# A change to a kernel

A Trainium2 kernel in raw Bass. Each change is traced through the code before it is run; then its result is given, and at the end why.

## The inputs

From the reference program:

~~~python
kernel_name = 'mk_gnn_resnorm_d4_gnn_r8_3fb17f'
~~~

The reference program's inputs, by name, type and shape:

~~~text
x: float32 [6250, 64]
src: int32 [206250]
dst: int32 [206250]
edge_attr_64: float32 [206250, 64]
L0_gnn_M_W: float32 [64, 128]
L0_gnn_M_b: float32 [64]
L0_gnn_U_W: float32 [64, 128]
L0_gnn_U_b: float32 [64]
L1_gnn_W1: float32 [64, 32]
L1_gnn_b1: float32 [32]
L1_gnn_W2: float32 [32, 64]
L1_gnn_b2: float32 [64]
L2_gnn_W_node: float32 [64, 64]
L2_gnn_W_edge: float32 [64, 64]
L2_gnn_attn_query: float32 [4, 16]
L2_gnn_attn_key: float32 [4, 16]
L2_gnn_attn_edge: float32 [4, 16]
L2_gnn_bias: float32 [64]
L3_gnn_W1: float32 [64, 64]
L3_gnn_b1: float32 [64]
L3_gnn_gamma1: float32 [64]
L3_gnn_beta1: float32 [64]
L3_gnn_W2: float32 [64, 64]
L3_gnn_b2: float32 [64]
L3_gnn_gamma2: float32 [64]
L3_gnn_beta2: float32 [64]
~~~

## The kernel

This version passes the check below. Parts that the changes do not touch are left out, as marked.

~~~python
import concourse.bass as bass
from concourse import mybir
from contextlib import ExitStack
F32 = mybir.dt.float32
BF16 = mybir.dt.bfloat16
F16 = mybir.dt.float16
F8 = mybir.dt.float8e4
I32 = mybir.dt.int32
ALU = mybir.AluOpType
ACT = mybir.ActivationFunctionType
AX = mybir.AxisListType.X
P = 125
D = 64
HEADS = 4
# ... lines 15 to 20 stand in the diff
PAIRS = U // 2
EPS = 1e-5
WIN = 5
STEP = 25
WIN_EDGES = 2 * P
WINS = P // WIN
PEAK = 16384.0
MAX_COUNT = 15
ABUFS = 5
HIST_CHUNKS = 21
FIRST_BLOCK = 24
FLAG_AT = 0.5
HC = 10
HSTEPS = 8
AW = HD + 1
ROW2 = HEADS * AW
def gnn_kernel(nc, a, out):
    N, E = a["x"].shape[0], a["src"].shape[0]
    B, J = N // P, E // P
    CHUNKS = J // U
    WGROUPS = N // (WIN * P)
    ITER = CHUNKS // BUFS
    ABLOCKS = CHUNKS - FIRST_BLOCK
    assert ABLOCKS >= B and HIST_CHUNKS % BUFS == 0 and FIRST_BLOCK % BUFS == 0 and HIST_CHUNKS * HSTEPS * HC >= J and WINS * WIN == P
    assert B * P == N and J * P == E and CHUNKS * U == J and ITER * BUFS == CHUNKS
    ctx = ExitStack()
    with ctx:
# ... lines 48 to 50 left out
        def S(name):
            if name not in sems:
                sems[name] = ctx.enter_context(nc.semaphore(name))
            return sems[name]
        def dram(name, shape):
            return nc.dram_tensor(name, shape, F32, kind="Internal").ap()
        adjacency = nc.dram_tensor("adjacency", [ABLOCKS, P, B * P // 2], BF16, kind="Internal").ap()
        SEGS = P // STEP
        WROWS = E // P * SEGS + 2 * SEGS
        FILLERS = (WROWS // SEGS + 1) * P - STEP - E
        assert SEGS * STEP == P and FILLERS % SEGS == 0
        records = dram("records", [E + FILLERS, 2])
        wide_records = dram("wide_records", [WROWS, 2 * P])
        start_node = nc.dram_tensor("start_node", [N, 1], I32, kind="Internal").ap()
        tables = [dram(f"table{r}", [N, w]) for r, w in enumerate((D, 32, 32, ROW2, D, D))]
        sums = [dram(f"sums{r}", [E, w]) for r, w in enumerate((D, 32, 32, ROW2 + HEADS, D, D))]
        query_table = dram("query_table", [N, HEADS])
        query_start = dram("query_start", [E + N, HEADS])
        srcI = sb("srcI", [P, J + BUFS * U], I32)
        keep = sb("keep", [P, J])
        edge_logit = sb("edge_logit", [P, J, HEADS])
        big = sb("big", [P, J * HEADS])
        spare = sb("spare", [128, N])
        cross_sel = spare[0:P, :]
        X = sb("X", [P, B, D])
        Tflat = sb("Tflat", [P, B * (D + 2 * HEADS)])
        Zflat = sb("Zflat", [P, B * (ROW2 + HEADS)])
        tmpf = sb("tmpf", [P, B * (ROW2 + HEADS + 1)])
        idx = [sb(f"idx{k}", [P, U], I32) for k in range(BUFS)]
        gath_all = sb("gath_all", [P, BUFS * U * ROW2])
        gath = [gath_all[:, k * U * ROW2:(k + 1) * U * ROW2] for k in range(BUFS)]
        keepc = sb("keepc", [P, U])
        factor = sb("factor", [P, ROW2 * (U + 1)])
        values = sb("values", [P, ROW2 * (U + 1)])
# ... lines 85 to 98 stand in the diff
        WU = sb("WU", [128, D])
        WN = sb("WN", [128, 2 * (D + 2 * HEADS)])
        W11 = sb("W11", [128, D])
        W12 = sb("W12", [128, 128])
        W31 = sb("W31", [128, 128])
        W32 = sb("W32", [128, 128])
        w_edge2, w_node2, wtmp = prep[:, 384:384 + D], prep[:, 448:448 + D], prep[:, 512:512 + D]
        attn = prep[:, 576:576 + 3 * D].rearrange("p (m n) -> p m n", m=3)
        bias = sb("bias", [P, 11, D])
# ... lines 108 to 112 left out
        endI = sb("endI", [P, B], I32)
        startnI = sb("startnI", [P, B], I32)
        startI = sb("startI", [P, B], I32)
        firstI = sb("firstI", [P, 2], I32)
        nextI = sb("nextI", [P, 2], I32)
        edge_ends = sb("edge_ends", [P, 4])
# ... lines 119 to 122 left out
        winI = sb("winI", [P, 2, WGROUPS], I32)
        keys_all = sb("keys_all", [P, BUFS * WINS * 4])
        keys_of = [keys_all[:, k * WINS * 4:(k + 1) * WINS * 4].rearrange("p (w c) -> p w c", w=WINS) for k in range(BUFS)]
# ... lines 126 to 128 left out
        flagI = sb("flagI", [P, 1], I32)
# ... lines 130 to 141 left out
        hotP, hotB = [], []
        for n in range(2):
            hotP.append(big[:, o:o + HC * P // 2].bitcast(BF16).rearrange("p (j n) -> p j n", j=HC))
            o += HC * P // 2
            hotB.append(big[:, o:o + HC * B // 2].bitcast(BF16).rearrange("p (j n) -> p j n", j=HC))
            o += HC * B // 2
        assert o <= J * HEADS and HC % 2 == 0 and HSTEPS % 2 == 0
        XZ = big[:, 0:B * 2 * D].rearrange("p (b f) -> p b f", b=B)
        query = big[:, :].rearrange("p (j h) -> p j h", h=HEADS)
        dstI = Zflat[:, 0:J].bitcast(I32)
        JH = HIST_CHUNKS * HSTEPS * HC
        dstF = Zflat[:, JH:JH + J]
        node_half = Zflat[:, 0:JH].bitcast(BF16)
        pnode, bnode = node_half[:, 0:JH], node_half[:, JH:2 * JH]
        RAW = 4 * P
        raw = [t[:, n * RAW:(n + 1) * RAW].rearrange("p (c j v) -> p c j v", c=2, j=P)
# ... lines 158 to 164 stand in the diff
        junk = tmpf[:, 0:AB4].bitcast(F8)[:, 0:B * P].rearrange("p (b d) -> p b d", b=B)
        WK = WIN * B + P
        HOTS = 8
        winhot = [Tflat[:, n * WK:(n + 1) * WK].bitcast(BF16) for n in range(HOTS + 1)]
        assert BUFS * AB4 <= N and (HOTS + 1) * WK <= B * (D + 2 * HEADS) and WINS % HOTS == 1
        abuf_space = [values[:, 0:AB4], factor[:, 0:AB4], runs[:, 0:AB4], gath_all[:, 0:AB4], gath_all[:, AB4:2 * AB4]]
# ... lines 171 to 173 left out
        PARTS = {D: 2, 32: 3}
# ... lines 175 to 177 left out
        ps = ctx.enter_context(nc.psum_tensor("ps", [128, 8, BANK], F32))
# ... lines 179 to 194 left out
        def units(src, kind):
            if kind == "pair":
                return [src[:, 2 * u:2 * u + 2, :].rearrange("p b f -> p (b f)") for u in range(B // 2)]
            return [src[:, u, :] for u in range(B)]
        T64, T32, T72 = v3(Tflat, D), v3(Tflat, 32), v3(Tflat, D + 2 * HEADS)
        tmp64 = v3(tmpf, D)
        LINEARS = {
            "message": (units(X, "pair"), WG, 128),
            "update": (units(XZ, "one"), WU, D),
            "gcn11": (units(X, "pair"), W11, D),
            "gcn12": (units(tmp64, "pair"), W12, 128),
            "attend": (units(X, "pair"), WN, 2 * (D + 2 * HEADS)),
            "gcn31": (units(tmp64, "pair"), W31, 128),
            "gcn32": (units(tmp64, "pair"), W32, 128),
        }
        ORDER = list(LINEARS)
        group_base, g0 = {}, 0
        for name in ORDER:
            group_base[name] = g0
            g0 += -(-len(LINEARS[name][0]) // GROUP)
        def groups(name):
            us = LINEARS[name][0]
# ... lines 217 to 223 stand in the diff
        def pair_bank(p):
            return 7 if p == PAIRS_W - 1 else 4 + p % 3
        block = ctx.enter_context(nc.Block())
        @block.sync
        def _(sp):
# ... lines 229 to 246 stand in the diff
                    (WN[lo:hi, 72 * h:72 * h + D], a["L2_gnn_W_node"]),
                    (W31[lo:hi, lo:hi], a["L3_gnn_W1"]),
                    (W32[lo:hi, lo:hi], a["L3_gnn_W2"]),
                    (w_edge2[lo:hi, :], a["L2_gnn_W_edge"]),
                    (w_node2[lo:hi, :], a["L2_gnn_W_node"]),
                ):
                    load(dst, src, "loaded_w")
                    n += 1
            load(srcU[:, :], a["L0_gnn_U_W"], "loaded_w")
# ... lines 256 to 266 stand in the diff
                 keys_of[0][0:FILLERS // SEGS, 0:SEGS, 0:2], "records")
            def store_table(r, src):
                sp.wait_ge(PS("table_ready", r), seq(r) + 1)
                sp.dma_start(tables[r].rearrange("(b p) f -> p b f", p=P), src).then_inc(PS("table", r), 16)
            def gcn_loads(r, src):
                with sp.If(dense[0] == 1):
                    sp.wait_ge(S("parts_ready"), seq(r) + 1)
                    with sp.Fori(0, B // ABUFS) as i:
                        for k in range(ABUFS):
                            sp.wait_ge(S("a_used"), i * ABUFS + (seq(r) * B + k + 1))
                            sp.dma_start(pairs_of_bytes(abuf_space[k]),
                                         adjacency[bass.ds(i * ABUFS + k, 1), :, :].rearrange("a p n -> (a p) n")).then_inc(S(f"a{k}"), 16)
                with sp.Else():
                    store_table(r, src)
            store_table(0, T64)
            sp.wait_ge(S("zeros_ready"), 1)
            query_flat = query_start[0:E, :].rearrange("(p j) h -> p (j h)", p=P)
            for lo, hi in ((0, N), (N, J * HEADS)):
                sp.dma_start(query_flat[:, lo:hi], spare[0:P, 0:hi - lo]).then_inc(S("query_zero"), 16)
            edges = a["edge_attr_64"].rearrange("(p j) f -> p j f", p=P)
            def load_edges(i, k):
                sp.wait_ge(S("xt_turned"), (i * BUFS + k) * 2 + 2)
                sp.dma_start(chunk3(xe[k % BUFS], D), edges[:, bass.ds(i * (BUFS * U) + k * U, U), :]).then_inc(S(f"xe{k % BUFS}"), 16)
            with sp.Fori(0, HIST_CHUNKS // BUFS) as i:
# ... lines 291 to 293 left out
            sp.wait_ge(S("starts_ready"), 1)
            sp.dma_start(start_node.rearrange("(b p) a -> p b a", p=P), startnI[:, :].unsqueeze(2), allow_slow_non_contiguous=True).then_inc(S("starts_put"), 16)
            sp.wait_ge(S("starts_put"), 16)
            sp.dma_start(winI[:, 0, :].unsqueeze(2), start_node.rearrange("(g p d) a -> p g (d a)", g=WGROUPS, p=P)[:, :, 0:1],
                         allow_slow_non_contiguous=True).then_inc(S("starts_back"), 16)
            with sp.Fori(HIST_CHUNKS // BUFS, ITER - 1) as i:
# ... lines 300 to 303 left out
            sp.wait_ge(S("xe0"), 16 * ITER)
            sp.sem_inc(S("xe0"), 16)
            sp.wait_ge(S("flag_ready"), 1)
# ... lines 307 to 309 left out
            sp.wait_ge(S("table_ready"), 2)
            sp.dma_start(tables[3].rearrange("(b p) f -> p b f", p=P), T72[:, :, 0:ROW2]).then_inc(S("table"), 16)
            sp.dma_start(query_table.rearrange("(b p) f -> p b f", p=P), T72[:, :, ROW2:ROW2 + HEADS]).then_inc(S("query_table"), 16)
            sp.wait_ge(S("query_put"), 16 * B)
            sp.dma_start(big[:, :], query_start[0:E, :].rearrange("(p j) h -> p (j h)", p=P)).then_inc(S("query_back"), 16)
            gcn_loads(4, T64)
            gcn_loads(5, T64)
            sp.wait_ge(S("result"), 1)
            sp.dma_start(out.rearrange("(b p) f -> p b f", p=P), X[:, :, :]).then_inc(S("out"), 16)
            sp.wait_ge(S("out"), 16)
        @block.gpsimd
        def _(g):
            g.memset(ident[:, :], 0.0).then_inc(S("pool_const"), 1)
            g.memset(ones[:, :], 1.0).then_inc(S("pool_const"), 1)
            g.iota(iotaP[:, :], pattern=[[1, P]], base=0, channel_multiplier=0, allow_small_or_imprecise_dtypes=True).then_inc(S("pool_const"), 1)
            g.iota(iotaB[:, :], pattern=[[1, B]], base=0, channel_multiplier=0, allow_small_or_imprecise_dtypes=True).then_inc(S("pool_const"), 1)
            g.iota(node_no[:, :], pattern=[[P, B]], base=0, channel_multiplier=1, allow_small_or_imprecise_dtypes=True).then_inc(S("pool_const"), 1)
            g.iota(iotaW[:, :], pattern=[[1, WIN * B]], base=0, channel_multiplier=0, allow_small_or_imprecise_dtypes=True).then_inc(S("pool_const"), 1)
            g.iota(win_off[:, :], pattern=[[WIN * B, P]], base=0, channel_multiplier=0, allow_small_or_imprecise_dtypes=True).then_inc(S("pool_const"), 1)
            g.memset(shift4[:, :], 0.0).then_inc(S("pool_const"), 1)
            g.wait_ge(S("pool_const"), 8)
            g.affine_select(out=ident[:, :], in_=ident[:, :], compare_op=ALU.not_equal, fill=1.0, base=0,
                            pattern=[[-1, 128]], channel_multiplier=1).then_inc(S("pool_const"), 1)
            g.affine_select(out=tri[:, :], in_=ones[:, :], compare_op=ALU.is_gt, fill=0.0, base=0,
                            pattern=[[1, P]], channel_multiplier=-1).then_inc(S("pool_const"), 1)
            g.affine_select(out=tri_incl[:, :], in_=ones[:, :], compare_op=ALU.is_ge, fill=0.0, base=0,
                            pattern=[[1, P]], channel_multiplier=-1).then_inc(S("pool_const"), 1)
            g.affine_select(out=shift4[:, :], in_=shift4[:, :], compare_op=ALU.not_equal, fill=1.0, base=1 - WIN,
                            pattern=[[-1, P]], channel_multiplier=1).then_inc(S("pool_const"), 1)
            def gather(dst, table, index, sem):
# ... lines 340 to 349 left out
            def gather_chunks(r, w, r0, lo, hi):
                with g.Fori(lo, hi) as i:
# ... lines 352 to 364 left out
            def node_gather(r):
# ... lines 366 to 368 left out
                g.wait_ge(PS("z_free", r), seq(r) + 1)
                for b in range(B):
                    gather(v3(Zflat, w)[:, b, :], sums[r], endI[:, b:b + 1], PS("nodes_gathered", r))
            for r in range(6):
                if r == 3:
# ... lines 374 to 377 left out
                                             in_=T72[:, b, ROW2:ROW2 + HEADS], in_offset=None).then_inc(S("query_put"), 16)
                    g.wait_ge(S("query_table"), 16)
                    gather(w0[:, :], query_table, firstI[:, 0:1], S("query_first"))
                if r in GCN_NO:
                    with g.If(dense == 0):
                        edge_pass(r)
# ... lines 384 to 394 stand in the diff
        def _(pe):
            def linear(name):
                _, w, ncol = LINEARS[name]
                gs, base = groups(name), group_base[name]
# ... lines 399 to 419 stand in the diff
                w = CORRW[r]
                per = min(8, BANK // w)
                pe.wait_ge(PS("cross_in", r), seq(r) + 1)
                for b in range(B):
                    last = pe.matmul(ps[0:P, b // per, (b % per) * w:(b % per + 1) * w], cross_sel[:, b * P:(b + 1) * P], rhs,
                                     start=True, stop=True)
                last.then_inc(PS("cross_out", r), 1)
            def gcn_products(r, rhs):
                w = PASSW[r]
                with pe.If(dense == 1):
                    pe.wait_ge(S("peak_in"), seq(r) + 1)
                    pe.matmul(ps[0:P, 7, 0:P], ones[:, :], tmpf[:, 0:P], start=True, stop=True).then_inc(S("peak_out"), 1)
                    pe.wait_ge(S("parts_ready"), seq(r) + 1)
                    with pe.Fori(0, B // ABUFS) as i:
                        for k in range(ABUFS):
# ... lines 435 to 437 left out
                            for b in range(B):
                                last = pe.matmul(ps[0:P, k, 0:PARTS[w] * w], abuf[k][:, b, :],
                                                 parts(w)[:, b, :, :].rearrange("p t f -> p (t f)"), start=(b == 0), stop=(b == B - 1))
                            last.then_inc(S("a_used"), 1)
                with pe.Else():
                    crossing(r, rhs)
# ... lines 444 to 455 stand in the diff
            pe.sem_inc(S("xt_turned"), 2 * BUFS)
            pe.sem_inc(S("a_used"), ABUFS)
            def turn_edges(i, k, h):
                q = (i * BUFS + k) * 2 + h
                if h == 0:
                    pe.wait_ge(S(f"xe{k % BUFS}"), (i + k // BUFS) * 16 + 16)
                pe.wait_ge(S("xt_copied"), q + 1)
                for u in HALVES[h]:
                    v = u - HALVES[h][0]
                    last = pe.transpose(ps[:, v // 4, (v % 4) * P:(v % 4 + 1) * P], xe[k % BUFS][:, u * 2 * D:(u + 1) * 2 * D], ident[0:P, 0:P])
                last.then_inc(S("xt_turned"), 1)
            def edge_products(i, k, h):
# ... lines 468 to 470 left out
                for u in HALVES[h]:
                    v = u - HALVES[h][0]
                    last = pe.matmul(ps[0:P, 2 + v // 3, (v % 3) * 136:(v % 3 + 1) * 136], xT[:, u, :], WE[:, :], start=True, stop=True)
                last.then_inc(S("edge_done"), 1)
            def hist(i, k, parts):
                for part in parts:
                    pe.wait_ge(S("hot_ready"), (i * BUFS + k) * HSTEPS + (part + 1))
                    for j in range(HC):
                        last = pe.matmul(ps[0:P, 7, 0:B], hotP[part % 2][:, j, :], hotB[part % 2][:, j, :], start=False, stop=False, skip_group_check=True)
                    last.then_inc(S("hot_used"), 1)
            def windows(i, k, ws):
                for w in ws:
                    at = (i * BUFS - (FIRST_BLOCK - k)) * WINS + w
                    pair = (i * BUFS - (FIRST_BLOCK - k)) * PAIRS_W + w // 2
                    pe.wait_ge(S("winhot"), at + 1)
# ... lines 486 to 489 left out
                    for c in range(2):
                        last = pe.matmul(ps[0:P, bank, WIN * B * (w % 2):WIN * B * (w % 2 + 1)],
                                         hb[:, 2 * WIN * B + c * P:2 * WIN * B + (c + 1) * P],
                                         hb[:, c * WIN * B:(c + 1) * WIN * B], start=(c == 0), stop=(c == 1))
                    last.then_inc(S("win_done"), 1)
            def no_side(i, k, part):
                pass
            def turn_windows():
                pe.wait_ge(S("windows_gathered"), 16 * 2 * WGROUPS)
                for n in range(WGROUPS):
                    if n >= 3:
                        pe.wait_ge(S("keys_taken"), n - 2)
                    for m in range(4):
                        last = pe.transpose(ps[0:P, 4 + n % 3, m * P:(m + 1) * P], raw[n][:, m // 2, :, m % 2], ident[0:P, 0:P])
                    last.then_inc(S("windows_turned"), 1)
# ... lines 505 to 529 left out
            linear("update")
            linear("gcn11")
            gcn_products(1, chunk3(rows, 32)[:, U - 1, :])
            gcn_products(2, chunk3(rows, 32)[:, U - 1, :])
            linear("gcn12")
            linear("attend")
            pe.wait_ge(S("diag_ready"), 1)
            for m in range(6):
                last = pe.matmul(ps[0:P, m // 4, (m % 4) * P:(m % 4 + 1) * P], ones[:, :], v3(tmpf, P, 6)[:, m, :],
                                 start=True, stop=True)
            last.then_inc(S("diag_out"), 1)
            crossing(3, bnd[:, :])
            gcn_products(4, chunk3(rows, D)[:, U - 1, :])
            linear("gcn31")
# ... lines 544 to 546 left out
            linear("gcn32")
            column_sums(2)
            column_sums(3)
        @block.scalar
        def _(act):
            def linear(name):
                base = group_base[name]
# ... lines 554 to 563 stand in the diff
                act.wait_ge(S("root_in"), root_n[0])
                act.activation(rs_out[:, 0:w], rs_in[:, 0:w], ACT.Sqrt).then_inc(S("root_out"), 1)
            def expand(r, c, w):
                act.wait_ge(PS("keepc_ready", r), c + (seq(r) * CHUNKS + 1))
                act.copy(run3(factor, w)[:, :, 1:U + 1],
                         keepc[:, :].unsqueeze(1).to_broadcast([P, w, U])).then_inc(PS("factor_ready", r), 1)
            def store_rows(r, i, k, w):
# ... lines 571 to 576 left out
                if full > w:
                    act.copy(v[:, :, w:full], mrun[:, :, 1:U + 1].rearrange("p h j -> p j h")).then_inc(S("rows_max"), 1)
                    act.wait_ge(S("rows_max"), c + 1)
                act.copy(v[:, :, 0:w], run3(runs, w)[:, :, 1:U + 1].rearrange("p f j -> p j f")).then_inc(PS("rows_ready", r), 1)
# ... lines 581 to 589 left out
            linear("message")
            def copy_turned(i, k, h):
# ... lines 592 to 594 left out
                n, at = len(HALVES[h]), HALVES[h][0]
                act.copy(xT[:, at:at + 4, :], ps[:, 0, 0:4 * P].rearrange("p (u n) -> p u n", n=P))
                act.copy(xT[:, at + 4:at + n, :], ps[:, 1, 0:(n - 4) * P].rearrange("p (u n) -> p u n", n=P)).then_inc(S("xt_copied"), 1)
# ... lines 598 to 601 left out
            def copy_windows(i, k, pairs):
                at = (i * BUFS - (FIRST_BLOCK - k)) * WINS
                if 0 in pairs:
                    act.wait_ge(S(f"block_stored{k}"), (i - (FIRST_BLOCK // BUFS - 1)) * 16)
                for p in pairs:
                    n = min(2, WINS - 2 * p)
                    act.wait_ge(S("win_done"), at + (2 * p + n + HOTS))
# ... lines 609 to 612 left out
            def check_counts(i, k, part):
                pairs = WIN_PAIRS[part]
                lo, hi = pairs[0] * 2 * WIN, min((pairs[-1] + 1) * 2, WINS) * WIN
# ... lines 616 to 620 left out
            act.wait_ge(S("records"), 32)
            for n in range(SEGS):
                act.dma_start(wide_records.rearrange("(m s) f -> m s f", s=SEGS)[:, n, :],
                              records[n * STEP:n * STEP + WROWS // SEGS * P, :].rearrange("(m j) v -> m (j v)", j=P)).then_inc(S("wide_records"), 16)
# ... lines 625 to 654 left out
            act.copy(XZ[:, :, 0:D], X[:, :, :]).then_inc(S("xz_x"), 1)
# ... lines 656 to 667 left out
            with act.Fori(0, ITER) as i:
                for k in range(BUFS):
# ... lines 670 to 673 left out
                    act.copy(run3(factor, ROW2).rearrange("p (h e) j -> p h e j", h=HEADS)[:, :, :, 1:U + 1],
                             expo[:, 0, :, :].unsqueeze(2).to_broadcast([P, HEADS, AW, U])).then_inc(S("factor_ready"), 1)
# ... lines 676 to 679 left out
            act.activation(Tflat[:, 0:2 * B * HEADS], Tflat[:, 0:2 * B * HEADS], ACT.Exp).then_inc(S("nexp_out"), 1)
            root()
            for r in (4, 5):
# ... lines 683 to 687 left out
                linear("gcn31" if r == 4 else "gcn32")
# ... lines 689 to 691 left out
        def _(dve):
            done = [0]
            def do(ins):
                done[0] += 1
                ins.then_inc(S("dve"), 1)
                dve.wait_ge(S("dve"), done[0])
            def tell(name, n=1):
                dve.sem_inc(S(name), n)
            TT, TS, STT, CP = dve.tensor_tensor, dve.tensor_scalar, dve.scalar_tensor_tensor, dve.tensor_copy
            def over(t, w):
# ... lines 702 to 762 stand in the diff
                dve.wait_ge(S("lin_taken"), group_base[name] + n + 1)
            def product(name, op):
                ncol = LINEARS[name][2]
                per = 2 if len(LINEARS[name][0]) < B else 1
# ... lines 767 to 773 stand in the diff
                tell("root_in")
                roots[0] += 1
                dve.wait_ge(S("root_out"), roots[0])
                y, z = nt[:, 2, 0:w], nt[:, 3, 0:w]
                do(dve.reciprocal(y, rs_out[:, 0:w]))
                do(TT(z, y, y, ALU.mult))
                do(TT(z, z, rs_in[:, 0:w], ALU.mult))
                do(TS(z, z, -0.5, 1.5, ALU.mult, ALU.add))
                do(TT(t, y, z, ALU.mult))
            roots = [0]
            def layer_norm():
                m, v = nt[:, 0, 0:B], nt[:, 1, 0:B]
                do(dve.tensor_reduce(m, X[:, :, :], AX, ALU.add))
                do(TS(m, m, 1.0 / D, None, ALU.mult))
                do(TT(X[:, :, :], X[:, :, :], over(m, D), ALU.subtract))
                do(TT(tmp64, X[:, :, :], X[:, :, :], ALU.mult))
                do(dve.tensor_reduce(v, tmp64, AX, ALU.add))
                do(TS(v, v, 1.0 / D, EPS, ALU.mult, ALU.add))
                rsqrt(v)
                do(TT(X[:, :, :], X[:, :, :], over(v, D), ALU.mult))
            def copy_keep(r, i, k):
                TS(keepc[:, :], keep[:, bass.ds(i * (BUFS * U) + k * U, U)], 1.0, None, ALU.mult).then_inc(PS("keepc_ready", r), 1)
            def first_indices():
                for k in range(BUFS):
                    CP(idx[k][:, :], srcI[:, k * U:(k + 1) * U]).then_inc(S("idx_ready"), 1)
                dve.wait_ge(S("idx_ready"), BUFS)
            def next_indices(r, i, k):
                TS(idx[k][:, :], srcI[:, bass.ds(i * (BUFS * U) + (BUFS + k) * U, U)], 1, None, ALU.mult).then_inc(PS("idx_ready", r), 1)
            def scan(r, c, w):
# ... lines 803 to 809 left out
                CP(run3(values, w)[:, :, 0:1], run3(runs, w)[:, :, U:U + 1]).then_inc(PS("carried", r), 1)
# ... lines 811 to 823 left out
            def gcn_sums(r, table):
# ... lines 825 to 827 left out
                with dve.If(dense[0] == 1):
# ... lines 829 to 845 left out
                    with dve.Fori(0, B // ABUFS) as i:
                        for k in range(ABUFS):
# ... lines 848 to 851 left out
                            dve.tensor_reduce(part, ps[0:P, k, 0:PARTS[w] * w].rearrange("p (t f) -> p f t", t=PARTS[w]), AX, ALU.add).then_inc(S("a_taken"), 1)
                            dve.wait_ge(S("a_taken"), n + (ABUFS + 1))
                            at = bass.ds(i * ABUFS + k, 1)
                            STT(z[:, at, :].rearrange("p a f -> p (a f)"), part, back, table[:, at, :].rearrange("p a f -> p (a f)"),
# ... lines 856 to 859 left out
                with dve.Else():
                    tell("table_ready_gcn")
                    do(dve.memset(values[:, :], 0.0))
                    do(dve.memset(factor[:, :], 0.0))
                    with dve.Fori(0, ITER) as i:
                        for k in range(BUFS):
# ... lines 866 to 868 left out
                            CP(run3(values, w)[:, :, 1:U + 1], chunk3(gath[k], w).rearrange("p j f -> p f j")).then_inc(PS("values_ready", r), 1)
                            dve.wait_ge(PS("values_ready", r), c + (n0 * CHUNKS + 1))
                            next_indices(r, i, k)
                            scan(r, c, w)
                    finish_sums(r)
                    do(TT(z, z, table, ALU.add))
                    dve.sem_inc(S("dve"), BRANCH - (done[0] - before))
                done[0] = before + BRANCH
# ... lines 877 to 884 stand in the diff
            tell("checked")
# ... lines 886 to 892 stand in the diff
            tell("idx_ready_gcn", BUFS)
            tell("a_taken", ABUFS)
            tell("z_summed", ABUFS)
            def take_edges(i, k, h):
                q = (i * BUFS + k) * 2 + h
                cols = i * (BUFS * U) + k * U
# ... lines 899 to 901 left out
                for bank, at, n in banks:
                    v = ps[0:P, bank, 0:n * 68].rearrange("p (j f) -> p j f", j=n)
                    TS(edge_logit[:, bass.ds(cols + at, n), :], v[:, :, D:D + HEADS], 1.0, None, ALU.mult)
                if h == 0:
                    dve.wait_ge(S(f"gathered{k}"), (i + 1) * (16 * U))
                for bank, at, n in banks:
                    v = ps[0:P, bank, 0:n * 68].rearrange("p (j f) -> p f j", j=n)
                    last = TT(run3(values, D)[:, :, 1 + at:1 + at + n], g3[:, at:at + n, :].rearrange("p j f -> p f j"), v[:, 0:D, :], ALU.add)
                last.then_inc(S("edge_taken"), 1)
            def hist(i, k, parts):
                for part in parts:
                    n = (i * BUFS + k) * HSTEPS + part
                    dve.wait_ge(S("hot_used"), n + 1)
                    at = bass.ds((i * BUFS + k) * (HSTEPS * HC) + part * HC, HC)
                    TT(hotP[part % 2], pnode[:, at].unsqueeze(2).to_broadcast([P, HC, P]),
                       iotaP[:, :].unsqueeze(1).to_broadcast([P, HC, P]), ALU.is_equal)
                    TT(hotB[part % 2], bnode[:, at].unsqueeze(2).to_broadcast([P, HC, B]),
                       iotaB[:, :].unsqueeze(1).to_broadcast([P, HC, B]), ALU.is_equal).then_inc(S("hot_ready"), 1)
            def take_keys():
                do(dve.memset(keys[:, N // WIN * 4:], -1.0))
                for n in range(WGROUPS):
# ... lines 923 to 926 left out
                    STT(k4[:, :, :, 0], turned[:, :, :, 0], -float(n * P * WIN * B), win_off[:, :].unsqueeze(2).to_broadcast([P, P, 2]),
                        ALU.add, ALU.subtract).then_inc(S("keys_taken"), 1)
                dve.wait_ge(S("keys_taken"), WGROUPS)
            def window_keys(i, k):
                n = i * BUFS - (FIRST_BLOCK - k)
                TS(keys_all[:, k % BUFS * (WINS * 4):(k % BUFS + 1) * (WINS * 4)], keys[:, bass.ds(n * (WINS * 4), WINS * 4)], 1.0, None, ALU.mult).then_inc(S("keys_ready"), 1)
            def windows(i, k, ws):
                for w in ws:
                    at = (i * BUFS - (FIRST_BLOCK - k)) * WINS + w
                    dve.wait_ge(S("win_done"), at + 1)
                    hb = winhot[HOTS if w == WINS - 1 else w % HOTS]
                    for c in range(2):
                        TS(hb[:, c * WIN * B:(c + 1) * WIN * B], iotaW[:, :], keys_of[k][:, w, 2 * c:2 * c + 1], None, ALU.is_equal)
                        last = TS(hb[:, 2 * WIN * B + c * P:2 * WIN * B + (c + 1) * P], iotaP[:, :], keys_of[k][:, w, 2 * c + 1:2 * c + 2], None, ALU.is_equal)
                    last.then_inc(S("winhot"), 1)
            def keep_checks(n, k):
                dve.wait_ge(S("checked"), n + 1)
                dve.wait_ge(S("check_kept"), n + 1)
                TT(check_max, check_max, check_parts[k], ALU.max).then_inc(S("check_kept"), 1)
# ... lines 946 to 948 left out
            for lo, hi, side in ((0, HIST_CHUNKS // BUFS, hist), (HIST_CHUNKS // BUFS, FIRST_BLOCK // BUFS, no_side), (FIRST_BLOCK // BUFS, ITER, windows)):
# ... lines 950 to 975 left out
                do(CP(deg[:, :], ps[0:P, 7, 0:B]))
# ... lines 977 to 979 left out
                do(CP(tot, ps[0:P, 7, 128:128 + B]))
                do(dve.tensor_tensor_scan(before_block, ones[:, 0:B], tot, 0.0, ALU.mult, ALU.add))
                do(TT(before_block, before_block, tot, ALU.subtract))
                do(TT(cum[:, :], ps[0:P, 7, 64:64 + B], before_block, ALU.add))
                tell("cum_in")
                do(TT(first, cum[:, :], deg[:, :], ALU.subtract))
                before = rs_in[:, 0:B]
                divide(first, tot, before, STEP, nt[:, 3, 0:B], startnI[:, :], before, rs_out[:, 0:B])
                do(CP(startnI[:, :], tot))
                tell("starts_ready")
                dve.wait_ge(S("cum_out"), 2)
                do(TT(tot, ps[0:P, 7, 192:192 + B], first, ALU.subtract))
                do(TT(tot, tot, before, ALU.add))
                do(TS(tot, tot, float(WIN_EDGES), None, ALU.is_gt))
                do(dve.tensor_reduce(checks[:, 0:1], tot, AX, ALU.max))
                do(TS(endI[:, :], cum[:, :], -1.0, 0.0, ALU.add, ALU.max))
                tell("ends_ready")
                do(TS(mask[:, :], deg[:, :], 1.0, None, ALU.min))
                do(TT(first, first, mask[:, :], ALU.mult))
                do(TS(tot, mask[:, :], -1.0, 1.0, ALU.mult, ALU.add))
                do(TS(before_block, node_no[:, :], float(E), None, ALU.add))
                do(TT(tot, tot, before_block, ALU.mult))
                do(TT(startI[:, :], first, tot, ALU.add))
                do(TS(dis[:, :], deg[:, :], 1.0, None, ALU.add))
                rsqrt(dis[:, :])
            tell("x_fixed")
            dve.wait_ge(S("win_copied"), ABLOCKS * PAIRS_W + 3)
            for k in range(BUFS):
                dve.wait_ge(S(f"block_stored{k}"), 16 * (ABLOCKS // BUFS + 1))
            dve.wait_ge(S("win_done"), ABLOCKS * WINS + HOTS)
            tell("spare_free")
            keep_checks(ABLOCKS, BUFS - 1)
            dve.wait_ge(S("check_kept"), ABLOCKS + 2)
            do(dve.tensor_reduce(check_parts[0][:, 0:1], check_max, AX, ALU.max))
            tell("checks_in")
            dve.wait_ge(S("checks_out"), 1)
            do(TS(flagI[:, :], ps[0:P, 7, 256:257], FLAG_AT, None, ALU.is_le))
            tell("flag_ready")
            dense[0] = dve.value_load(flagI[0:1, 0:1], min_val=0, max_val=1)
            dve.wait_ge(S("cross_iota"), 1)
            do(TS(cross_sel[:, :], cross_sel[:, :], edge_ends[:, 0:1], edge_ends[:, 2:3], ALU.is_equal, ALU.mult))
# ... lines 1021 to 1023 left out
            do(CP(XZ[:, :, D:2 * D], z))
            tell("z_free")
            tell("in_update")
            product("update", lambda v, b0, nb: TT(tmp64[:, b0:b0 + nb, :], v, row(bias[:, 1, :], nb), ALU.add))
            do(STT(X[:, :, :], tmp64, 0.0, X[:, :, :], ALU.max, ALU.add))
            layer_norm()
            tell("in_gcn11")
            product("gcn11", lambda v, b0, nb: TT(T32[:, b0:b0 + nb, :], v, over(dis[:, b0:b0 + nb], 32), ALU.mult))
            z = gcn_sums(1, T32)
            do(TT(z, z, over(dis[:, :], 32), ALU.mult))
            do(TT(z, z, row(bias[:, 2, 0:32], B), ALU.add))
            do(STT(T32, z, 0.0, over(dis[:, :], 32), ALU.max, ALU.mult))
# ... lines 1036 to 1039 left out
            product("gcn12", lambda v, b0, nb: TT(X[:, b0:b0 + nb, :], X[:, b0:b0 + nb, :], v, ALU.add))
            do(TT(X[:, :, :], X[:, :, :], row(bias[:, 3, :], B), ALU.add))
            layer_norm()
            tell("in_attend")
            product("attend", lambda v, b0, nb: CP(T72[:, b0:b0 + nb, :], v))
# ... lines 1045 to 1055 left out
            with dve.Fori(0, ITER) as i:
                for k in range(BUFS):
# ... lines 1058 to 1074 left out
                    TT(expo[:, 1, :, :], logitT[:, :, :], mrun[:, :, 1:U + 1], ALU.subtract).then_inc(S("expo_in"), 1)
# ... lines 1076 to 1197 left out
~~~

## The check

Each version is built for the chip and then run in the instruction-level simulator with its race detector on. The run must end, and the outputs must be finite and agree with the reference within bounds. A version can fail by a data race, a semaphore race, a deadlock, NaN or inf, wrong values, a read of memory that it has not written, or a refusal by the build. The simulator fills memory that was never written with NaN and refuses most reads of bytes that still belong to an earlier tile. The race detector takes semaphore waits and drains, with what follows from them, as order. Queue order serves between TensorE's matmuls and transposes, except in the row-tile case below; on another engine it does not order a compute instruction's write after an earlier compute instruction's read, whatever the distance. It also counts as data races, when nothing orders them, two engines on one PSUM bank and 32-partition quadrant, reads included; two matmuls from different row tiles of one tiling mode into one bank and quadrant; and two Pool instructions in which different Q7 cores both read or both write the same 16 partitions, the cores being counted from each operand's start partition. A wait on an engine's compute instruction covers its earlier compute instructions. Most reads of SBUF or PSUM bytes last written under another tensor's name are refused, padding included.

## Change 1, to the kernel above

~~~diff
--- before.py
+++ after.py
@@ -15,6 +15,7 @@
 HD = D // HEADS
 BIG = 1.0e30
 GROUP = 3
+LIN = 3
 BANK = 512
 U = 22
 BUFS = 3
@@ -85,14 +86,14 @@
         runs = sb("runs", [P, ROW2 * (U + 1)])
         rows = sb("rows", [P, U * (ROW2 + HEADS)])
         xT = sb("xT", [128, PAIRS, P])
-        lin_in = [xT[:, 4 * i:4 * i + GROUP, :] for i in range(2)]
+        lin_in = [xT[:, 4 * i:4 * i + GROUP, :] for i in range(LIN)]
         ident = sb("ident", [128, 128])
         ones = sb("ones", [P, P])
         tri = sb("tri", [P, P])
         iotaP = sb("iotaP", [P, P], BF16)
         iotaB = sb("iotaB", [P, B], BF16)
         node_no = sb("node_no", [P, B])
-        prep = xT[:, :, :].rearrange("p u n -> p (u n)")
+        prep = spare[:, 3 * J:]
         srcG, srcE, srcU = prep[:, 0:128], prep[:, 128:256], prep[0:D, 256:384]
         WG = sb("WG", [128, 128])
         WE = sb("WE", [128, 2 * (D + HEADS)])
@@ -158,7 +159,7 @@
                for t, count in ((Tflat, 7), (tmpf, WGROUPS - 7)) for n in range(count)]
         raw_flat = [t[:, n * RAW:(n + 1) * RAW] for t, count in ((Tflat, 7), (tmpf, WGROUPS - 7)) for n in range(count)]
         keys = Zflat[:, 0:(ABLOCKS + 1) * WINS * 2].bitcast(BF16)
-        edge_rec = Tflat[:, 0:2 * J].rearrange("p (j v) -> p j v", v=2)
+        edge_rec = edge_logit[:, J // 2:, :].rearrange("p j (a v) -> p (j a) v", v=2)
         AB4 = B * P // 4 + 1
         ablock_space = [spare[0:P, n * AB4:(n + 1) * AB4] for n in range(BUFS)]
         ablock = [t.bitcast(F8)[:, 0:B * P].rearrange("p (b d) -> p b d", b=B) for t in ablock_space]
@@ -217,7 +218,7 @@
             return [us[i:i + GROUP] for i in range(0, len(us), GROUP)]
         BIASES = ("L0_gnn_M_b", "L0_gnn_U_b", "L1_gnn_b1", "L1_gnn_b2", "L2_gnn_bias", "L3_gnn_b1", "L3_gnn_gamma1",
                   "L3_gnn_beta1", "L3_gnn_b2", "L3_gnn_gamma2", "L3_gnn_beta2")
-        W_LOADS = 18 + 4 + len(BIASES)
+        W_LOADS = 16 + 3 + len(BIASES)
         HALVES = (range(0, 6), range(6, PAIRS))
         SIDE = ((range(0, 3), range(3, 6), range(6, HSTEPS)), (range(0, 8), range(8, 16), range(16, WINS)))
         PAIRS_W = (WINS + 1) // 2
@@ -229,18 +230,20 @@
             dense = [None]
             def load(dst, src, sem="loaded"):
                 sp.dma_start(dst, src).then_inc(S(sem), 16)
-            load(srcI[:, 0:J], a["src"].rearrange("(p j) -> p j", p=P), "loaded_idx")
-            load(dstI, a["dst"].rearrange("(p j) -> p j", p=P), "loaded_idx")
+            load(X[:, :, :], a["x"].rearrange("(b p) f -> p b f", p=P), "loaded_m")
+            sp.wait_ge(S("zeroed"), 1)
+            for h in range(2):
+                load(srcG[D * h:D * h + D, D * h:D * h + D], a["L0_gnn_M_W"][:, 0:D], "loaded_m")
+            load(bias[:, 0, :], a[BIASES[0]].rearrange("(a n) -> a n", a=1).to_broadcast([P, D]), "loaded_m")
+            load(srcI[:, 0:J], a["src"].rearrange("(p j) -> p j", p=P), "loaded_src")
+            load(dstI, a["dst"].rearrange("(p j) -> p j", p=P), "loaded_dst")
             dst2 = a["dst"].rearrange("(p j) -> p j", p=P)
-            load(firstI[:, :], dst2[:, 0:2], "loaded_idx")
-            sp.wait_ge(S("zeroed"), 1)
-            load(nextI[0:P - 1, :], dst2[1:P, 0:2], "loaded_idx")
-            load(X[:, :, :], a["x"].rearrange("(b p) f -> p b f", p=P), "loaded_x")
+            load(firstI[:, :], dst2[:, 0:2], "loaded_dst")
+            load(nextI[0:P - 1, :], dst2[1:P, 0:2], "loaded_dst")
             n = 0
             for h in range(2):
                 lo, hi = D * h, D * h + D
                 for dst, src in (
-                    (srcG[lo:hi, lo:hi], a["L0_gnn_M_W"][:, 0:D]),
                     (srcE[lo:hi, lo:hi], a["L0_gnn_M_W"][:, D:2 * D]),
                     (W11[lo:hi, 32 * h:32 * h + 32], a["L1_gnn_W1"]),
                     (W12[lo:lo + 32, lo:hi], a["L1_gnn_W2"]),
@@ -256,11 +259,11 @@
             for m, name in enumerate(("edge", "key", "query")):
                 row = a[f"L2_gnn_attn_{name}"].rearrange("(a h) d -> a (h d)", a=1)
                 load(attn[:, m, :], row.to_broadcast([128, D]), "loaded_w")
-            for m, name in enumerate(BIASES):
+            for m, name in tuple(enumerate(BIASES))[1:]:
                 v = a[name].rearrange("(a n) -> a n", a=1)
                 w = v.shape[1]
                 load(bias[:, m, 0:w], v.to_broadcast([P, w]), "loaded_w")
-            assert n + 4 + len(BIASES) == W_LOADS
+            assert n + 3 + len(BIASES) == W_LOADS
             sp.wait_ge(S("records_ready"), 1)
             load(records[0:E, :].rearrange("(p j) v -> p j v", p=P), edge_rec, "records")
             load(records[E:E + FILLERS, :].rearrange("(p c) v -> p c v", c=SEGS),
@@ -384,11 +387,12 @@
                         node_gather(r)
                 else:
                     edge_pass(r)
+                    if r == 0:
+                        g.wait_ge(S("spare_free"), 1)
+                        g.iota(cross_sel[:, :], pattern=[[1, N]], base=0, channel_multiplier=0,
+                               allow_small_or_imprecise_dtypes=True).then_inc(S("cross_iota"), 1)
                     node_gather(r)
                 if r == 0:
-                    g.wait_ge(S("spare_free"), 1)
-                    g.iota(cross_sel[:, :], pattern=[[1, N]], base=0, channel_multiplier=0,
-                           allow_small_or_imprecise_dtypes=True).then_inc(S("cross_iota"), 1)
                     g.wait_ge(S("flag_ready"), 1)
                     dense = g.value_load(flagI[0:1, 0:1], min_val=0, max_val=1)
         @block.tensor
@@ -399,21 +403,22 @@
                 pe.wait_ge(S("in_" + name), 1)
                 def turn(n):
                     q = base + n
-                    if q >= 2:
-                        pe.wait_ge(S("lin_copied"), q - 1)
+                    if q >= LIN:
+                        pe.wait_ge(S("lin_copied"), q - LIN + 1)
                     for i, u in enumerate(gs[n]):
-                        last = pe.transpose(ps[:, q % 2, i * P:(i + 1) * P], u, ident[0:P, 0:P])
+                        last = pe.transpose(ps[:, q % LIN, i * P:(i + 1) * P], u, ident[0:P, 0:P])
                     last.then_inc(S("lin_turned"), 1)
-                turn(0)
+                for n in range(LIN - 1):
+                    turn(n)
                 for n in range(len(gs)):
-                    if n + 1 < len(gs):
-                        turn(n + 1)
+                    if n + LIN - 1 < len(gs):
+                        turn(n + LIN - 1)
                     q = base + n
                     pe.wait_ge(S("lin_copied"), q + 1)
-                    if q >= 2:
-                        pe.wait_ge(S("lin_taken"), q - 1)
+                    if q >= LIN:
+                        pe.wait_ge(S("lin_taken"), q - LIN + 1)
                     for i in range(len(gs[n])):
-                        last = pe.matmul(ps[0:P, 2 + q % 2, i * ncol:(i + 1) * ncol], lin_in[q % 2][:, i, :], w[:, 0:ncol],
+                        last = pe.matmul(ps[0:P, LIN + q % LIN, i * ncol:(i + 1) * ncol], lin_in[q % LIN][:, i, :], w[:, 0:ncol],
                                          start=True, stop=True)
                     last.then_inc(S("lin_done"), 1)
             def crossing(r, rhs):
@@ -444,12 +449,13 @@
             def column_sums(n):
                 pe.wait_ge(S("colsum_in"), n + 1)
                 pe.matmul(ps[0:P, 7, 0:D], ones[:, :], nt[:, 0, :], start=True, stop=True).then_inc(S("colsum_out"), 1)
+            pe.wait_ge(S("loaded_m"), 16 * 4)
+            pe.wait_ge(S("pool_const"), 12)
+            pe.transpose(ps[:, 6, 192:320], srcG[:, :], ident[:, :]).then_inc(S("w_turned"), 1)
+            linear("message")
             pe.wait_ge(S("loaded_w"), 16 * W_LOADS)
-            pe.wait_ge(S("pool_const"), 12)
-            pe.transpose(ps[:, 0, 0:128], srcG[:, :], ident[:, :])
-            pe.transpose(ps[:, 1, 0:128], srcE[:, :], ident[:, :])
-            pe.transpose(ps[:, 2, 0:D], srcU[:, :], ident[0:D, 0:D]).then_inc(S("w_turned"), 1)
-            linear("message")
+            pe.transpose(ps[:, 6, 0:128], srcE[:, :], ident[:, :])
+            pe.transpose(ps[:, 6, 128:192], srcU[:, :], ident[0:D, 0:D]).then_inc(S("w_turned"), 1)
             pe.wait_ge(S("hist_zero"), 1)
             pe.matmul(ps[0:P, 7, 0:B], hotP[0][:, 0, :], hotB[0][:, 0, :], start=True, stop=False, skip_group_check=True).then_inc(S("hist_begun"), 1)
             pe.sem_inc(S("hot_used"), 2)
@@ -554,10 +560,10 @@
                 for n, us in enumerate(groups(name)):
                     q = base + n
                     act.wait_ge(S("lin_turned"), q + 1)
-                    if q >= 2:
-                        act.wait_ge(S("lin_done"), q - 1)
+                    if q >= LIN:
+                        act.wait_ge(S("lin_done"), q - LIN + 1)
                     w = len(us)
-                    act.copy(lin_in[q % 2][:, 0:w, :], ps[:, q % 2, 0:w * P].rearrange("p (u n) -> p u n", u=w)).then_inc(S("lin_copied"), 1)
+                    act.copy(lin_in[q % LIN][:, 0:w, :], ps[:, q % LIN, 0:w * P].rearrange("p (u n) -> p u n", u=w)).then_inc(S("lin_copied"), 1)
             root_n = [0]
             def root(w=B):
                 root_n[0] += 1
@@ -702,61 +708,6 @@
                 return t.unsqueeze(2).to_broadcast([P, t.shape[1], w])
             def row(t, n):
                 return t.unsqueeze(1).to_broadcast([P, n, t.shape[1]])
-            for t in (srcG, srcE, W11, W12, W31, W32, WE, WN):
-                do(dve.memset(t[:, :], 0.0))
-            do(dve.memset(nextI[:, :], -1))
-            tell("zeroed")
-            do(dve.memset(keep[:, 0:1], 0.0))
-            do(dve.memset(factor[:, :], 0.0))
-            do(dve.memset(hotP[0], 0.0))
-            do(dve.memset(hotB[0], 0.0))
-            tell("hist_zero")
-            dve.wait_ge(S("loaded_idx"), 64)
-            do(CP(srcI[:, J:J + BUFS * U], srcI[:, 0:BUFS * U]))
-            do(CP(dstF, dstI))
-            do(TT(keep[:, 1:J], dstF[:, 1:J], dstF[:, 0:J - 1], ALU.is_equal))
-            q, rest, off = (spare[0:P, n * J:(n + 1) * J] for n in range(3))
-            qI, srcF = tmpf[:, 0:J].bitcast(I32), tmpf[:, J:2 * J]
-            def divide(t, quotient, remainder, by, q, qI, rest, off):
-                do(TS(qI, t, 1.0 / by, -0.5 + 0.5 / by, ALU.mult, ALU.add))
-                do(CP(q, qI))
-                do(STT(rest, q, -float(by), t, ALU.mult, ALU.add))
-                do(TS(off, rest, 0.0, None, ALU.is_lt))
-                do(TT(q, q, off, ALU.subtract))
-                do(STT(rest, off, float(by), rest, ALU.mult, ALU.add))
-                do(TS(off, rest, float(by), None, ALU.is_ge))
-                do(TT(quotient, q, off, ALU.add))
-                do(STT(remainder, off, -float(by), rest, ALU.mult, ALU.add))
-            do(CP(srcF, srcI[:, 0:J]))
-            divide(srcF, srcF, edge_rec[:, :, 1], P, q, qI, rest, off)
-            do(STT(edge_rec[:, :, 0], dstF, float(B), srcF, ALU.mult, ALU.add))
-            do(dve.memset(keys_of[0][:, :, :], -1.0))
-            tell("records_ready")
-            do(dve.memset(pnode[:, J:JH], -1.0))
-            do(dve.memset(bnode[:, J:JH], -1.0))
-            divide(dstF, bnode[:, 0:J], pnode[:, 0:J], P, q, qI, rest, off)
-            do(dve.memset(spare[0:P, :], 0.0))
-            tell("zeros_ready")
-            do(CP(edge_ends[:, 0:1], dstF[:, J - 1:J]))
-            do(CP(edge_ends[:, 1:2], nextI[:, 0:1]))
-            do(TT(edge_ends[:, 2:3], edge_ends[:, 0:1], edge_ends[:, 1:2], ALU.is_equal))
-            dve.wait_ge(S("pool_const"), 12)
-            dve.wait_ge(S("w_turned"), 1)
-            do(CP(WG[:, :], ps[:, 0, 0:128]))
-            for h in range(2):
-                lo, hi = D * h, D * h + D
-                do(CP(WE[lo:hi, 68 * h:68 * h + D], ps[lo:hi, 1, lo:hi]))
-            do(CP(WU[:, :], ps[:, 2, 0:D]))
-            for m, (w, t, at, step) in enumerate(((w_edge2, WE, D, 68), (w_node2, WN, D, 72), (w_node2, WN, D + HEADS, 72))):
-                do(TT(wtmp[:, :], w[:, :], attn[:, m, :], ALU.mult))
-                for h in range(2):
-                    lo, hi = D * h, D * h + D
-                    do(dve.tensor_reduce(t[lo:hi, step * h + at:step * h + at + HEADS],
-                                         wtmp[lo:hi, :].rearrange("p (h d) -> p h d", h=HEADS), AX, ALU.add))
-            dve.wait_ge(S("loaded_x"), 16)
-            tell("in_message")
-            tell("z_free")
-            dve.wait_ge(S("records"), 32)
             def take(name, n, us, ins):
                 dve.wait_ge(S("lin_done"), group_base[name] + n + 1)
                 ins(n, us).then_inc(S("lin_taken"), 1)
@@ -767,7 +718,7 @@
                 for n, us in enumerate(groups(name)):
                     nb = len(us) * per
                     b0 = n * GROUP * per
-                    v = ps[0:P, 2 + (group_base[name] + n) % 2, 0:len(us) * ncol].rearrange("p (b f) -> p b f", b=nb)
+                    v = ps[0:P, LIN + (group_base[name] + n) % LIN, 0:len(us) * ncol].rearrange("p (b f) -> p b f", b=nb)
                     take(name, n, us, lambda n, us: op(v, b0, nb))
             def rsqrt(t, w=B):
                 do(CP(rs_in[:, 0:w], t))
@@ -877,8 +828,66 @@
                 return z
             BRANCH = 32
             dense = [None]
+            for t in (srcG, srcE, W11, W12, W31, W32, WE, WN):
+                do(dve.memset(t[:, :], 0.0))
+            do(dve.memset(nextI[:, :], -1))
+            tell("zeroed")
+            dve.wait_ge(S("pool_const"), 12)
+            dve.wait_ge(S("w_turned"), 1)
+            do(CP(WG[:, :], ps[:, 6, 192:320]))
+            dve.wait_ge(S("loaded_m"), 16 * 4)
+            tell("in_message")
             product("message", lambda v, b0, nb: TT(T64[:, b0:b0 + nb, :], v, row(bias[:, 0, :], nb), ALU.add))
             tell("table_ready")
+            dve.wait_ge(S("loaded_src"), 16)
+            do(CP(srcI[:, J:J + BUFS * U], srcI[:, 0:BUFS * U]))
+            first_indices()
+            do(dve.memset(keep[:, 0:1], 0.0))
+            do(dve.memset(factor[:, :], 0.0))
+            do(dve.memset(hotP[0], 0.0))
+            do(dve.memset(hotB[0], 0.0))
+            tell("hist_zero")
+            dve.wait_ge(S("loaded_dst"), 48)
+            do(CP(dstF, dstI))
+            do(TT(keep[:, 1:J], dstF[:, 1:J], dstF[:, 0:J - 1], ALU.is_equal))
+            q, rest, off = (spare[0:P, n * J:(n + 1) * J] for n in range(3))
+            qI, srcF = tmpf[:, 0:J].bitcast(I32), tmpf[:, J:2 * J]
+            def divide(t, quotient, remainder, by, q, qI, rest, off):
+                do(TS(qI, t, 1.0 / by, -0.5 + 0.5 / by, ALU.mult, ALU.add))
+                do(CP(q, qI))
+                do(STT(rest, q, -float(by), t, ALU.mult, ALU.add))
+                do(TS(off, rest, 0.0, None, ALU.is_lt))
+                do(TT(q, q, off, ALU.subtract))
+                do(STT(rest, off, float(by), rest, ALU.mult, ALU.add))
+                do(TS(off, rest, float(by), None, ALU.is_ge))
+                do(TT(quotient, q, off, ALU.add))
+                do(STT(remainder, off, -float(by), rest, ALU.mult, ALU.add))
+            do(CP(srcF, srcI[:, 0:J]))
+            divide(srcF, srcF, edge_rec[:, :, 1], P, q, qI, rest, off)
+            do(STT(edge_rec[:, :, 0], dstF, float(B), srcF, ALU.mult, ALU.add))
+            do(dve.memset(keys_of[0][:, :, :], -1.0))
+            tell("records_ready")
+            do(dve.memset(pnode[:, J:JH], -1.0))
+            do(dve.memset(bnode[:, J:JH], -1.0))
+            divide(dstF, bnode[:, 0:J], pnode[:, 0:J], P, q, qI, rest, off)
+            do(CP(edge_ends[:, 0:1], dstF[:, J - 1:J]))
+            do(CP(edge_ends[:, 1:2], nextI[:, 0:1]))
+            do(TT(edge_ends[:, 2:3], edge_ends[:, 0:1], edge_ends[:, 1:2], ALU.is_equal))
+            dve.wait_ge(S("w_turned"), 2)
+            for h in range(2):
+                lo, hi = D * h, D * h + D
+                do(CP(WE[lo:hi, 68 * h:68 * h + D], ps[lo:hi, 6, lo:hi]))
+            do(CP(WU[:, :], ps[:, 6, 128:192]))
+            for m, (w, t, at, step) in enumerate(((w_edge2, WE, D, 68), (w_node2, WN, D, 72), (w_node2, WN, D + HEADS, 72))):
+                do(TT(wtmp[:, :], w[:, :], attn[:, m, :], ALU.mult))
+                for h in range(2):
+                    lo, hi = D * h, D * h + D
+                    do(dve.tensor_reduce(t[lo:hi, step * h + at:step * h + at + HEADS],
+                                         wtmp[lo:hi, :].rearrange("p (h d) -> p h d", h=HEADS), AX, ALU.add))
+            tell("z_free")
+            do(dve.memset(spare[0:P, :], 0.0))
+            tell("zeros_ready")
+            dve.wait_ge(S("records"), 32)
             do(dve.memset(values[:, :], 0.0))
             do(dve.memset(checks[:, :], 0.0))
             do(dve.memset(check_bias, -float(MAX_COUNT)))
@@ -886,7 +895,6 @@
             tell("check_kept")
             tell("carried")
             tell("carried_gcn")
-            first_indices()
             tell("edge_taken")
             tell("edge_done", 2)
             tell("win_done", HOTS)
~~~

### Trace

1. Inventory of the diff, in its order.
   - `LIN = 3` is added. `lin_in` becomes three slots of `xT`. `prep` moves from `xT` to `spare[:, 3 * J:]`.
   - `edge_rec` moves from `Tflat` to the second half of `edge_logit`.
   - `W_LOADS` becomes `16 + 3 + len(BIASES)`. SP issues `X`, `srcG` and bias 0 first, on `loaded_m`; `loaded_src` and `loaded_dst` replace `loaded_idx`.
   - Pool: the `cross_sel` iota moves ahead of `node_gather(0)`.
   - PE: `linear` runs three deep, on banks 0-2 and 3-5. The weight transposes go to bank 6, with `w_turned` counted to 2.
   - ACT: `linear` uses `LIN`.
   - DVE: the setup block moves below the helper definitions; the message product comes before most of it, and `first_indices()` comes earlier.

2. Sizes. `dstF = Zflat[:, JH:JH + J]` with JH = 21*8*10 = 1680 has to fit 72*B. `ABLOCKS >= B` needs CHUNKS >= B + 24, CHUNKS is a multiple of 3, and J = 22*CHUNKS <= 1680 gives CHUNKS <= 75. B is a multiple of 10 (fives and pairs). B = 40 needs J <= 1200, against at least 66*22 = 1452, so it fails. B = 50 gives CHUNKS = 75, J = 1650, N = 6250, and 3330 <= 3600.

3. Does `prep` fit in `spare`? 3J = 4950, so 1300 columns remain. `attn` ends at 576 + 192 = 768, which fits. The scratch `q, rest, off` ends at column 4950, so `divide` never touches `prep`.

4. Who clears `spare` while `prep` is live? `do(dve.memset(spare[0:P, :], 0.0))` comes after the `WE`, `WU` and `wtmp` work. PE's reads of `srcE` and `srcU` end at the second `w_turned`, which DVE waited for; each DVE use closes through `do`. SP reads the zeros after `zeros_ready`. The DMA writes into `prep` are covered too: PE waits `loaded_m` and `loaded_w` for all of them before that increment. Closed.

5. `lin_in`: slot 2 is `xT[:, 8:11, :]`, and PAIRS = 11, so it ends exactly at the bound. Whether unseen names alias that slot cannot be read from the printed lines.

6. `edge_rec`: 825*4 = 3300 floats, rearranged to 1650 x 2, with strides that merge. `take_edges` later overwrites those columns, but `dve.wait_ge(S("records"), 32)` still precedes the loop. `T64` no longer shares bytes with the records, so the earlier product is harmless to them.

7. Load counts. The loop had nine loads per half, 18; now eight, 16. Adding `srcU`, three `attn` and ten biases gives 30 = 16 + 3 + 11; the assert agrees. `loaded_m` has X, two `srcG` and one bias: 64. `loaded_dst` has `dstI`, `firstI` and `nextI`: 48. `loaded_src`: 16. Every wait takes a full total, which is what the Trainium skill's page "DMA: Bandwidth & Descriptors" demands before data counts as landed. No printed line still names `loaded_x` or `loaded_idx`.

8. PE `linear` on "message": 25 pairs, 9 groups, base 0. Turns 0 and 1 have no wait. At n = 0, turn 2 has q = 2, no wait; then `lin_copied` >= 1 and the matmul goes to bank 3. At n = 1, turn 3 waits `lin_copied` >= 1 and reuses bank 0, whose group 0 is copied. At n = 3 the matmul waits `lin_taken` >= 1, so bank 3 is free. ACT at q = 3 waits `lin_done` >= 1 before rewriting slot 0. Trip n = 8 turns nothing and writes bank 5 after `lin_taken` >= 6. "update" starts at q = 9: bank 0 after `lin_copied` >= 7. No cycle appears, and every linear has at least two groups. The widest output is 3*144 = 432 of 512 columns.

9. Bank 6. `srcG` goes to columns 192:320 and DVE copies `WG` after `w_turned` >= 1. PE's next write there comes after `linear("message")`, which waited `in_message`, told after that copy completed. DVE's second read follows `w_turned` >= 2, and windows use bank 6 only after `starts_ready` work later in DVE's stream. No collision.

10. Could `edge_products` write bank 3 while DVE still reads the message results? PE waits `hist_zero` right after the weight transposes, and DVE tells it after the whole product, each `take` having waited for `lin_taken`. ACT's reads of banks 0-2 are closed by `lin_copied`.

11. `WE` is now written after `in_message` and `hist_zero`, so neither covers PE's `edge_products` reading it. What does? DVE tells `edge_taken` and `edge_done` (2) only after the `WE` reductions. Their consumers lie in omitted lines. `last.then_inc(S("edge_taken"), 1)` and the credits show them as the free signals for banks 2-3 and for `xT`; a first trip needs at least one. `WU` and `WN` are used after `in_update` and `in_attend`.

12. Early start-up cycle? DVE gives `zeroed`; SP loads; PE needs `loaded_m` and `pool_const`; DVE takes `w_turned` 1 and gives `in_message`. SP's weight loads wait on nothing more. `records_ready`, then `table_ready` (already told), then `zeros_ready`: from `table_ready` to `zeros_ready` DVE waits on other engines only for `loaded_src`, `loaded_dst` and `w_turned` 2. PE reaches that without `hist_zero`. No cycle.

13. `first_indices()` early: `srcI` and its tail are complete through `do`; it follows `loaded_src`. Gathers still wait for the table. `factor` is cleared before any `keepc_ready`, so ACT's `expand` comes after.

14. Pool: the iota waits `spare_free` before `node_gather(0)`. DVE's printed steps before `spare_free` wait on windows, stores and `win_done`, not on gathered nodes; its use of z comes after `cross_iota`. The Zflat gather now comes later than the last key read, which is stronger. No deadlock in the printed lines.

15. `divide`, `row`, `product` and `first_indices` are all defined before use; the later `divide(first, ...)` still follows its definition. The buffers that are placed anew remain fp32 in SBUF or PSUM.

16. Weighing. No printed access is left unordered. The riskiest is PE's read of `WE`, now written after `in_message`; the credits `tell("edge_taken")` and `tell("edge_done", 2)` behind it close it, with their waits unseen. Aliases of `xT` columns 8 to 10 and stale waits in omitted lines are the remaining doubt. The forecast is a pass.

Verdict before the run: it passes the check (chance of passing: 84 in 100).

### Result

The version failed with a data race.

~~~text
RaceCondition: Single-core race (core 0)
WRITE(spare) without proper synchronization with prior op READ(spare) which is Activation instruction #1481, but this WRITE is only synchronized with Activation instructions through #1480.
Prior Instruction I-7229 : ACT Activation out=[dt.float8e4@tmpf_set+80:[[14600, 125], [125, 50], [1, 45]], dt.float32@checks_set+11:[[16, 125], [1, 1]]] in=[dt.float8e4@spare_set+12584:[[25000, 125], [125, 50], [1, 45]], dt.float32@checks_set+15:[[16, 125], [1, 1]], 1, 0] func=ActivationFunctionType.Relu  update:S[checked]++1
Current Instruction I-1002 :  PL Iota wait:S[spare_free]>=1 out=[dt.float32@spare_set:[[6250, 125], [1, 6250]]] pattern=[[1, 6250]] base=0 channel_multiplier=0  update:S[cross_iota]++1
~~~

## Trying a fix

Pool's `iota` rewrites `spare[0:P, :]` after `spare_free` >= 1, while ACT instruction #1481, the Relu of a count check over columns 80 to 124 of a block in `spare`, may still be reading; the order reaches only #1480. DVE tells `spare_free` after `win_copied`, `block_stored` and `win_done`. None counts that read: `checked` does, and its last wait stands in `keep_checks(ABLOCKS, BUFS - 1)`, one line later. Moving the iota ahead of `node_gather(0)` set this off; the old place likely inherited ACT's order from the gather's waits on stored rows. A repair can put all checks before the tell. With the credit `tell("checked")`, the wait for ABLOCKS + 1 = 52 covers all 51 blocks. Telling after it keeps the early iota; no other printed tell frees `spare`.

~~~diff
--- before.py
+++ after.py
@@ -1016,6 +1016,6 @@
                 dve.wait_ge(S(f"block_stored{k}"), 16 * (ABLOCKS // BUFS + 1))
             dve.wait_ge(S("win_done"), ABLOCKS * WINS + HOTS)
+            keep_checks(ABLOCKS, BUFS - 1)
             tell("spare_free")
-            keep_checks(ABLOCKS, BUFS - 1)
             dve.wait_ge(S("check_kept"), ABLOCKS + 2)
             do(dve.tensor_reduce(check_parts[0][:, 0:1], check_max, AX, ALU.max))
~~~

DVE now passes `checked` >= 52 before it tells `spare_free`, so the iota follows #1481 and every earlier ACT read. No count changes. The last check should need nothing from the iota or the node gathers, so no cycle is expected. A second fault could still show: another order once inherited through `node_gather(0)`, such as the `query_zero` DMA's read of `spare`, or an alias in left-out lines. Those remain less likely than a pass. Chance of passing: 85 in 100.

The patched version passed the check.

The run confirms that the order was missing and that `checked` >= 52 supplies it; it does not confirm how the order arose before change 1, a guess at left-out lines. The patched version was not run on a chip. The patch cures the fault and keeps the early iota, giving up its overlap with the last check. That `checked` rises once per block stands in left-out lines; the message shows only the one increment, on the last part of a block. A wait for `checked` >= 52 on Pool just before the iota should also do, but was not run.

## Why change 1 failed

The check states the deciding rule: order comes from waits and drains and what follows from them, so a wait on an ACT compute instruction covers the instruction it counts and ACT's earlier compute instructions, never a later one. Before change 1 the gather ran first and likely carried the order; of its waits only `z_free` is printed. The Trainium skill's page "Trainium Architecture — The Big Picture" calls unsynchronised concurrent access to the same memory a real hazard, so a chip could count overwritten bytes and corrupt `flagI`.

The trace in hindsight. Step 14 is where the fault was missed, by an omission and not by a false sentence. It says the printed steps before `spare_free` "wait on windows, stores and `win_done`", and asked only about deadlock and the Zflat gather, not whether those waits cover every reader of `spare`.

The printed code gave the warning. `ablock_space` lies in `spare`; `junk` has the same `[P, B, P]` fp8 shape; `check_counts` sits on ACT; and the wait on `checked` came just after the tell. Of the body of `check_counts` only the column bounds are printed, but this was enough to ask whether ACT still reads the last block.

Step 4 looked at who clears `spare` while `prep` lives, never at the later overwrite by the iota. Step 16's "No printed access is left unordered" is false: the printed iota write is left unordered against the ACT read. The `WE` read that it ranks riskiest is not the fault, and neither are the aliases and stale waits that it lists as the remaining doubt: the patched version left all of them as they were and passed. The message bears out the B = 50 and N = 6250 of step 2.

To carry over. When a write into a reused buffer is moved ahead of other waits on its engine, list every reader of that buffer and check that the waits still ahead of the write, with what follows from them, cover the completion of each of those readers, not just the copies and stores of the same data.
